# A change to a kernel

A Trainium2 kernel in raw Bass for eight cores. Each change is traced through the code before it is run; then its result is given, and at the end why.

## The inputs

From the reference program:

~~~python
kernel_name = 'mk_seq_preln_d1_jaxref_1024_5deb16'
def setup_inputs(seed: int = 0):
    np.random.seed(seed)
    _w = jnp.asarray
    def _L0_attn_setup():
        import jax, jax.numpy as jnp
        import numpy as np
        HEAD_SIZE = 64
        key = jax.random.key(seed)
        ks = jax.random.split(key, 5)
        B, N, D, H, E, O = (2, 2048, 1024, 16, HEAD_SIZE, 1024)
        return {'query': jax.random.normal(ks[0], (B, N, D), dtype=jnp.float32), 'Wq': jax.random.normal(ks[1], (H, D, E), dtype=jnp.float32) / np.sqrt(D), 'Wk': jax.random.normal(ks[2], (H, D, E), dtype=jnp.float32) / np.sqrt(D), 'Wv': jax.random.normal(ks[3], (H, D, E), dtype=jnp.float32) / np.sqrt(D), 'Wp': jax.random.normal(ks[4], (H * E, O), dtype=jnp.float32) / np.sqrt(H * E), 'bp': jnp.zeros((O,), dtype=jnp.float32)}
    _L0_attn_in = _L0_attn_setup()
    def _L0_ffn_setup():
        import jax, jax.numpy as jnp
        import numpy as np
        THRESHOLD = 0.1
        key = jax.random.key(seed)
        k1, k2, k3 = jax.random.split(key, 3)
        B, S, D, E = (4, 4096, 1024, 8)
        inputs = jax.random.normal(k1, (B, S, D), dtype=jnp.float32)
        gate_w = jax.random.normal(k2, (D, E), dtype=jnp.float32) * 0.02
        gate_b = jnp.zeros((E,), dtype=jnp.float32)
        expert_w = jax.random.normal(k3, (E, D, D), dtype=jnp.float32) * 0.02
        expert_b = jnp.zeros((E, D), dtype=jnp.float32)
        return {'inputs': inputs, 'gate_w': gate_w, 'gate_b': gate_b, 'expert_w': expert_w, 'expert_b': expert_b}
    _L0_ffn_in = _L0_ffn_setup()
    _d = {
        "L0_attn_query": _L0_attn_in["query"],
        "L0_attn_Wq": _L0_attn_in["Wq"],
        "L0_attn_Wk": _L0_attn_in["Wk"],
        "L0_attn_Wv": _L0_attn_in["Wv"],
        "L0_attn_Wp": _L0_attn_in["Wp"],
        "L0_attn_bp": _L0_attn_in["bp"],
        "L0_ffn_gate_w": _L0_ffn_in["gate_w"],
        "L0_ffn_gate_b": _L0_ffn_in["gate_b"],
        "L0_ffn_expert_w": _L0_ffn_in["expert_w"],
        "L0_ffn_expert_b": _L0_ffn_in["expert_b"],
    }
    _x0 = _d["L0_attn_query"]
    _d["L0_attn_query"] = jax.random.normal(jax.random.fold_in(jax.random.key(seed), 1), (4, 4096, 1024), dtype=_x0.dtype)
    del _x0
    return _d
~~~

## The kernel

This version passes the check below. Parts that the changes do not touch are left out, as marked.

~~~python
import numpy as np
from contextlib import ExitStack
import concourse.bass as bass
import concourse.mybir as mybir
from concourse.bass_utils import run_bass_kernel_spmd
F32 = mybir.dt.float32
BF16 = mybir.dt.bfloat16
AF = mybir.ActivationFunctionType
ALU = mybir.AluOpType
AX = mybir.AxisListType.X
CFG_FULL = dict(D=1024, H=16, NSEQ=4096, QH=2048, NE=8)
def build_program(cfg):
    D, H, NSEQ, QH, NE = (cfg[k] for k in ("D", "H", "NSEQ", "QH", "NE"))
    DC = D // 128
    NP = H // 2
    NT = QH // 128
    TB = 512
    NTB = NSEQ // TB
    NQB = QH // TB
    NCH = NSEQ // 128
    NB = NP * NQB
    NS = NB * NCH
    NTASK = NE * 2
    NOST = 4
    NEST = 4
    nc = bass.Bass(trn_type="TRN2", target_bir_lowering=False)
    def dram_in(name, shape):
        return nc.dram_tensor(name, shape, F32, kind="ExternalInput").ap()
# ... lines 29 to 39 left out
    y = nc.dram_tensor("y", [QH, D], F32, kind="ExternalOutput").ap()
    Kd = nc.dram_tensor("Kd", [NP, 128, 2, NSEQ], BF16, kind="Internal").ap()
    Qd = nc.dram_tensor("Qd", [NP, 128, 2, QH], BF16, kind="Internal").ap()
    Vd = nc.dram_tensor("Vd", [NP, 128, NCH, 256], BF16, kind="Internal").ap()
    es = ExitStack()
    with es:
        def sb(name, shape, dt=F32):
            return es.enter_context(nc.sbuf_tensor(name, shape, dt))
# ... lines 48 to 51 left out
        rec = sb("rec", [128, 8])
# ... lines 53 to 64 left out
        K1 = 1024
        def at(name, off, shape, dt=F32):
            return nc.alloc_sbuf_tensor_at(name, shape, dt, offset=base + off)
        VW = 130
        kb = [at("kb%d" % i, 65 * K1 // 2 * i, [128, 2 * NSEQ], BF16) for i in range(2)]
        vb = [at("vb%d" % i, 65 * K1 // 2 * i + 16 * K1, [128, NCH * 2 * VW], BF16) for i in range(2)]
        qb_ = [at("qb%d" % i, 65 * K1 + 2 * K1 * i, [128, 2 * TB], BF16) for i in range(3)]
        pb = [at("pb%d" % i, 71 * K1 + 6 * K1 * i, [128, 2048], BF16) for i in range(4)]
        pl = [at("pl%d" % i, 75 * K1 + 6 * K1 * i, [128, 1024], BF16) for i in range(4)]
        ev = at("ev", 95 * K1, [128, 8 * 129])
        onr = at("onr", 99 * K1 + 512, [128, TB])
        wpst = at("wpst", 101 * K1 + 512, [128, TB])
        oh = at("oh", 104 * K1, [128, NP * QH], BF16)
        ol = at("ol", 136 * K1, [128, NP * QH], BF16)
        wph = at("wph", 168 * K1, [128, DC * D], BF16)
        wpl = at("wpl", 184 * K1, [128, DC * D], BF16)
        wkh = at("wkh", 32 * K1 + 512, [128, DC * D], BF16)
        wkl = at("wkl", 48 * K1 + 512, [128, DC * D], BF16)
# ... lines 83 to 91 left out
        WPLACE = (184, 188, 16, 20, 24, 28)
        wst = [at("wst%d" % i, o * K1, [128, D]) for i, o in enumerate(WPLACE)]
        NW = len(WPLACE)
# ... lines 95 to 106 left out
        sT = at("sT", 194 * K1, [128, NT * 128], BF16)
        xh2 = at("xh2", 104 * K1, [128, DC * QH], BF16)
        xl2 = at("xl2", 136 * K1, [128, DC * QH], BF16)
        def psum(on, name, w):
            return on.enter_context(nc.psum_tensor(name, [128, w], F32))
        with ExitStack() as e1:
            psG = [psum(e1, "psG%d" % i, 512) for i in range(4)]
            psT = [psum(e1, "psT%d" % i, 1024) for i in range(2)]
        with ExitStack() as e1:
            psO = [psum(e1, "psO%d" % i, 512) for i in range(3)]
            psR = psum(e1, "psR", 512)
            psS = [psum(e1, "psS%d" % i, 1024) for i in range(2)]
        with ExitStack() as e1:
            psX = psum(e1, "psX", 1024)
            psM = psum(e1, "psM", 512)
            psE = psum(e1, "psE", 512)
            psP = [psum(e1, "psP%d" % i, 1024) for i in range(2)]
        def sm(name):
            return es.enter_context(nc.semaphore(name))
        tTr, tG, tS, tP, tB, tPj, tGm, tSt, tBe, tY = (
            sm(n) for n in ("tTr", "tG", "tS", "tP", "tB", "tPj", "tGm", "tSt", "tBe", "tY"))
        aRs, aHi, aW, aG, aE, aV, aO, aWp, aGe, aSc, aEw, aBp, aBe = (
            sm(n) for n in ("aRs", "aHi", "aW", "aG", "aE", "aV", "aO", "aWp", "aGe", "aSc", "aEw", "aBp", "aBe"))
        vIn, vSt, vLn, vLo, vW, vG, vP, vV, vN, vO, vWp, vOn = (
            sm(n) for n in ("vIn", "vSt", "vLn", "vLo", "vW", "vG", "vP", "vV", "vN", "vO", "vWp", "vOn"))
        vX, vZ, vS, vSh, vBp, vBk, vBe, vEw, vY = (
            sm(n) for n in ("vX", "vZ", "vS", "vSh", "vBp", "vBk", "vBe", "vEw", "vY"))
        dC, dP0, dP7, dBp, dBe, dO, dWp = (sm(n) for n in ("dC", "dP0", "dP7", "dBp", "dBe", "dO", "dWp"))
        dI = sm("dI")
        dXp = [sm("dXp%d" % i) for i in range(4)]
        dX = [sm("dX%d" % i) for i in range(2)]
        dW = [sm("dW%d" % i) for i in range(NW)]
        dS = [sm("dS%d" % i) for i in range(NOST)]
        dKV = [sm("dKV%d" % i) for i in range(2)]
        dQ = [sm("dQ%d" % i) for i in range(3)]
        dR = [sm("dR%d" % i) for i in range(2)]
        dE = [sm("dE%d" % i) for i in range(NEST)]
        block = es.enter_context(nc.Block())
        def gens(tb):
            out = [("k", p) for p in range(NP)]
            if tb < NQB:
                out += [("q", p) for p in range(NP)]
            return out + [("v", (h, t)) for h in range(2) for t in range(4)]
        def first_gen(tb):
            return 24 * min(tb, NQB) + 16 * max(tb - NQB, 0)
        NG = first_gen(NTB)
        NLN = NSEQ // 128
        def side(tb, j):
            i = j - 8 if tb == 0 else j
            return (4 * (tb + 1) + i // 4, i % 4) if tb + 1 < NTB and 0 <= i < 16 else (None, None)
        def weight_chunks(tb, j):
            if tb > 0 or j < 4 or j >= 16:
                return range(0)
            return range(2 * j, 2 * j + 2) if j < 8 else range(j + 8, j + 9)
        def x_place(L):
            if L < 4:
                return xpro[L], dXp[L], 16
            return xst[L % 2], dX[L % 2], 16 * ((L - 4) // 2 + 1)
        WSRC = [wk] * 8 + [wq] * 8 + [wv] * 8
        WHI = [wkh] * 8 + [wqh] * 8 + [wvh] * 8
        WLO = [wkl] * 8 + [wql] * 8 + [wvl] * 8
        def wcols(q):
            c = q % 8
            return slice(c * D, (c + 1) * D)
        def xt_half(buf, L, h):
            return bass.AP(buf[(L // 4) % 2], h * 4 * TB + (L % 4) * 128, [[DC * TB, 128], [TB, 4], [1, 128]])
        def x2_half(buf, t, h):
            return bass.AP(buf, h * 4 * QH + t * 128, [[DC * QH, 128], [QH, 4], [1, 128]])
        def out_parts(g, kind):
            o = ost[g % NOST]
            if kind == "v":
                return tuple(bass.AP(o, z, [[2 * TB, 128], [128, 8], [1, 64]]) for z in (64, 0))
            return o[:, 0:TB], o[:, TB:2 * TB]
        def ph(b, s, t):
            i = s * TB + t * 128
            return pb[b][:, 2 * i + 1:2 * (i + 128):2]
        def regions():
            return [(r // 2, r % 2, r // 3, r % 3 * 129) for r in range(8)]
        def values_of(b, c0, c1):
            return bass.AP(vb[b], c0 * 2 * VW, [[NCH * 2 * VW, 128], [VW, 2 * (c1 - c0)], [1, 128]])
        BW = (387, 387, 258)
        def steps_after(B):
            return (B + 1) * NCH
        def sync_prog(e):
            def x_tile(L):
                x, sem, _ = x_place(L)
                if L >= 6:
                    e.wait_ge(vLn, L - 1)
                e.dma_start(x[:, :], xin[L * 128:(L + 1) * 128, :]).then_inc(sem, 16)
            def w_chunk(q):
                c = q % 8
                if q >= NW:
                    e.wait_ge(vW, q - NW + 1)
                e.dma_start(wst[q % NW][:, :], WSRC[q][c * 128:(c + 1) * 128, :]).then_inc(dW[q % NW], 16)
            x_tile(0)
# ... lines 202 to 214 left out
            def first_pair(tb, sem):
                e.dma_start(kb[0][:, :].rearrange("p (z n) -> p z n", z=2)[:, :, tb * TB:(tb + 1) * TB],
                            Kd[0, :, :, tb * TB:(tb + 1) * TB]).then_inc(sem, 16)
                e.dma_start(values_of(0, tb * 4, tb * 4 + 4),
                            Vd[0, :, tb * 4:(tb + 1) * 4, :].rearrange("p c (h f) -> p (c h) f", h=2)).then_inc(sem, 16)
            def stored(g):
                for s in range(NOST):
                    n = (g - s) // NOST + 1
                    if n > 0:
                        e.wait_ge(dS[s], 16 * n)
            def q_block(B):
                p, qb = divmod(B, NQB)
                b = B % 3
                if B >= 3:
                    e.wait_ge(tS, (B - 2) * NCH)
                e.dma_start(qb_[b][:, :].rearrange("p (z n) -> p z n", z=2),
                            Qd[p, :, :, qb * TB:(qb + 1) * TB]).then_inc(dQ[b], 16)
            for tb in range(NTB):
                g0 = first_gen(tb)
                for j, (kind, k) in enumerate(gens(tb)):
                    g = g0 + j
                    L, phase = side(tb, j)
                    if phase == 2 and L + 1 < NLN:
                        x_tile(L + 1)
                    for q in weight_chunks(tb, j):
                        if q + NW < len(WSRC):
                            w_chunk(q + NW)
                    e.wait_ge(vG, g + 1)
                    o = ost[g % NOST]
                    if kind == "v":
# ... lines 245 to 265 left out
            for B in range(NB):
                p, qb = divmod(B, NQB)
                if qb == 0 and p + 1 < NP:
                    if p == 0:
                        e.wait_ge(tG, NG)
                    else:
                        e.wait_ge(tP, NQB * NCH * p)
                    e.dma_start(kb[(p + 1) % 2][:, :].rearrange("p (z n) -> p z n", z=2),
                                Kd[p + 1, :, :, :]).then_inc(dKV[(p + 1) % 2], 16)
                    e.dma_start(values_of((p + 1) % 2, 0, NCH),
                                Vd[p + 1, :, :, :].rearrange("p c (h f) -> p (c h) f", h=2)).then_inc(dKV[(p + 1) % 2], 16)
                if B + 2 < NB:
                    q_block(B + 2)
                if 8 <= B < 24:
                    i = B - 8
                    if i >= 1:
                        e.wait_ge(vWp, i)
                    c, h = divmod(i, 2)
                    e.dma_start(wpst[:, :], wp[c * 128:(c + 1) * 128, h * TB:(h + 1) * TB]).then_inc(dWp, 16)
            def res_tile(t):
                e.dma_start(acc[:, t * D:(t + 1) * D], xin[t * 128:(t + 1) * 128, :]).then_inc(dR[t // 8], 16)
            e.wait_ge(tP, NQB * NCH * (NP - 1))
            for t in range(8):
                res_tile(t)
            e.wait_ge(tP, NS)
            for t in range(8, NT):
                res_tile(t)
            def expert_chunk(ti, c):
                ei, h = divmod(ti, 2)
                n = ti * DC + c
                if n >= NEST:
                    e.wait_ge(vEw, n - NEST + 1)
                e.dma_start(est[n % NEST][:, :], we[ei, c * 128:(c + 1) * 128, h * TB:(h + 1) * TB]).then_inc(dE[n % NEST], 16)
# ... lines 299 to 315 left out
        def y_tile(e, ti, t):
            h = ti % 2
            e.wait_ge(vY, ti * NT + t + 1)
            e.dma_start(y[t * 128:(t + 1) * 128, h * TB:(h + 1) * TB],
                        acc[:, t * D + h * TB:t * D + (h + 1) * TB]).then_inc(dO, 16)
        def tensor_prog(e):
            def mm3(out, lh, ll, rh, rl, start, stop):
                e.matmul(out, lh, rh, start=start, stop=False)
                e.matmul(out, lh, rl, start=False, stop=False)
                return e.matmul(out, ll, rh, start=False, stop=stop)
            def transposes(L):
                e.wait_ge(vLn, L + 1)
                if L >= 2:
                    e.wait_ge(vLo, 2 * (L - 1))
                for h in range(2):
                    for j in range(4):
                        c = h * 4 + j
                        r = e.transpose(psT[L % 2][:, c * 128:(c + 1) * 128],
                                        lnx[L % 2][:, c * 128:(c + 1) * 128], ident[:, :])
                    r.then_inc(tTr, 1)
            def project(tb, j, kind, k):
# ... lines 337 to 339 left out
                if g >= 4:
                    e.wait_ge(vG, g - 3)
                if j == 0 and tb > 0:
                    e.wait_ge(vLo, 8 * (tb + 1))
                for c in range(DC):
                    if tb == 0 and j in (8, 16):
                        e.wait_ge(vW, j + c + 1)
                    if kind == "v":
                        h, t = k
# ... lines 349 to 357 left out
            def first_keys():
                e.wait_ge(vLo, 8)
                for c in range(DC):
                    e.wait_ge(vW, c + 1)
                    xs = slice(c * TB, (c + 1) * TB)
                    for p in range(4):
                        ws = slice(c * D + p * 128, c * D + (p + 1) * 128)
                        r = mm3(psG[p][:, :], wkh[:, ws], wkl[:, ws], xth[0][:, xs], xtl[0][:, xs],
                                c == 0, c == DC - 1)
                        if c == DC - 1:
                            r.then_inc(tG, 1)
# ... lines 369 to 376 left out
                    L, phase = side(tb, j)
                    if phase == 2:
                        transposes(L)
            def scores(n):
                B, c = divmod(n, NCH)
                p, qb = divmod(B, NQB)
                if n >= 2:
                    e.wait_ge(aE, n - 1)
                if c == 0:
                    e.wait_ge(dQ[B % 3], 16 * (B // 3 + 1))
                    if qb == 0:
                        if p == 0:
                            e.wait_ge(dP0, 32 * (NTB - 1))
                        else:
                            e.wait_ge(dKV[p % 2], 32 * ((p - 1) // 2 + 1) if p % 2 else 32 * (p // 2))
                if n == NCH - 4:
                    e.wait_ge(dP7, 32)
                k, q = kb[p % 2], qb_[B % 3]
                for i, (zk, zq) in enumerate(((0, 0), (0, 1), (1, 0))):
                    for s in range(2):
                        rows = slice(64 * s, 64 * s + 64)
                        r = e.matmul(psS[n % 2][:, s * 512:(s + 1) * 512],
                                     k[rows, zk * NSEQ + c * 128:zk * NSEQ + (c + 1) * 128],
                                     q[rows, zq * TB:(zq + 1) * TB], start=(i == 0), stop=(i == 2))
                r.then_inc(tS, 1)
            def values(n):
                B, c = divmod(n, NCH)
                v = vb[(B // NQB) % 2]
                b = n % 4
                e.wait_ge(vP, n + 1)
                if n == 0:
                    e.wait_ge(vG, NG)
                    e.wait_ge(vOn, 1)
                if c == 0 and B == NQB:
                    e.wait_ge(vOn, 2)
                for t, s, bank, col in regions():
                    if c == 0 and B >= 1 and col == 0:
                        if bank < 2:
                            e.wait_ge(aV, 2 * (B - 1) + bank + 1)
                        else:
                            e.wait_ge(vV, B)
                    o = (2 * c + s) * VW
                    i = s * TB + t * 128
                    e.matmul(psO[bank][:, col:col + 129], ph(b, s, t), v[:, o:o + 129],
                             start=(c == 0 and col == 0), stop=False)
                    r = e.matmul(psO[bank][:, col + 64:col + 129], pl[b][:, i:i + 128], v[:, o + 64:o + 129],
                                 start=False, stop=(c == NCH - 1 and col + 129 == BW[bank]))
                r.then_inc(tP, 1)
            def turn(B):
                e.wait_ge(vN, 2 * (B + 1))
                if B >= 1:
                    e.wait_ge(vO, 2 * B)
                for t in range(4):
                    r = e.transpose(psR[:, t * 128:(t + 1) * 128], onr[:, t * 128:(t + 1) * 128], ident[:, :])
                r.then_inc(tB, 1)
            for k in range(NS // 2):
                scores(2 * k)
                scores(2 * k + 1)
                B, r = divmod(2 * k, NCH)
                if r == 12 and B >= 1:
                    turn(B - 1)
                if k >= 1:
                    values(2 * k - 2)
                    values(2 * k - 1)
            values(NS - 2)
            values(NS - 1)
            turn(NB - 1)
            def project_out(t):
                ps = psP[t % 2]
                if t >= 2:
                    e.wait_ge(vX, t - 1)
                else:
                    e.wait_ge(aE, NS)
                if t == 0:
                    e.wait_ge(vWp, 16)
                if t % 4 == 0:
                    e.wait_ge(vO, 2 * (NB - NQB + t // 4 + 1))
                for p in range(NP):
                    os = slice(p * QH + t * 128, p * QH + (t + 1) * 128)
                    for h in range(2):
                        ws = slice(p * D + h * TB, p * D + (h + 1) * TB)
                        mm3(ps[:, h * TB:(h + 1) * TB], oh[:, os], ol[:, os], wph[:, ws], wpl[:, ws],
                            p == 0, False)
                for h in range(2):
                    r = e.matmul(ps[:, h * TB:(h + 1) * TB], onesk[:, :], bpk[:, h * TB:(h + 1) * TB],
                                 start=False, stop=True)
                r.then_inc(tPj, 1)
            def transposes2(t):
                L = NLN + t
                e.wait_ge(vLn, L + 1)
                if t >= 1:
                    e.wait_ge(vLo, 2 * L)
                else:
                    e.wait_ge(aV, 2 * NB)
                for h in range(2):
                    for j in range(4):
                        c = h * 4 + j
                        r = e.transpose(psX[:, c * 128:(c + 1) * 128], ln2[t % 2][:, c * 128:(c + 1) * 128],
                                        ident[:, :])
                    r.then_inc(tTr, 1)
            def gate(t):
                e.wait_ge(vLo, 2 * (NLN + t + 1))
                if t == 0:
                    e.wait_ge(vV, NB)
                for c in range(DC):
                    xs = slice(c * QH + t * 128, c * QH + (t + 1) * 128)
                    r = mm3(psM[:, t * NE:(t + 1) * NE], xh2[:, xs], xl2[:, xs], gwh[:, c * NE:(c + 1) * NE],
                            gwl[:, c * NE:(c + 1) * NE], c == 0, c == DC - 1)
                r.then_inc(tGm, 1)
            def gates_turned(t):
                if t == 0:
                    e.wait_ge(vSh, 1)
                    e.wait_ge(vO, 2 * NB)
                if t >= 2:
                    e.wait_ge(aSc, t - 1)
                e.matmul((psM, psE)[t % 2][:, 128:256], s128[:, t * 128:(t + 1) * 128],
                         identb[:, :], start=True, stop=True).then_inc(tSt, 1)
            def expert_bias(h, t):
                n = h * NT + t
                if n == 0:
                    e.wait_ge(aSc, NT)
                    e.wait_ge(vBk, 2)
                else:
                    e.wait_ge(vBe, n)
                e.matmul(psE[:, :], sT[:, t * 128:(t + 1) * 128], bek[:, h * TB:(h + 1) * TB],
                         start=True, stop=True).then_inc(tBe, 1)
            def expert_tile(ti, t):
# ... lines 504 to 512 left out
                if ti == 0:
                    e.wait_ge(vLo, 2 * (NLN + t + 1))
                for c in range(DC):
                    xs = slice(c * QH + t * 128, c * QH + (t + 1) * 128)
# ... lines 517 to 535 left out
        def scalar_prog(a):
            def root(L):
                a.wait_ge(vSt, L + 1)
                a.activation(stats[:, 3:4], stats[:, 2:3], AF.Sqrt).then_inc(aRs, 1)
            def upper(L):
                for h in range(2):
                    a.wait_ge(tTr, 2 * L + h + 1)
                    a.copy(xt_half(xth, L, h), psT[L % 2][:, h * 512:(h + 1) * 512]).then_inc(aHi, 1)
            def weight(q):
                a.wait_ge(dW[q % NW], 16 * (q // NW + 1))
                a.copy(WHI[q][:, wcols(q)], wst[q % NW][:, :]).then_inc(aW, 1)
            def small_upper():
                a.wait_ge(dC, 32)
                a.copy(gwh[:, :], gstg[:, :]).then_inc(aBp, 1)
                a.copy(identb[:, :], ident[:, :]).then_inc(aBp, 1)
                a.wait_ge(dBp, 32)
                for r in (0, 32):
                    a.copy(bph[r:r + 1, :], bp32[r:r + 1, :]).then_inc(aBp, 1)
            a.wait_ge(dI, 16)
            for L in range(4):
# ... lines 556 to 561 left out
            for tb in range(NTB):
                for j, (kind, k) in enumerate(gens(tb)):
# ... lines 564 to 571 left out
                    if kind == "v":
                        src = src.rearrange("t (p f) -> t p f", p=8)
                    a.copy(hi, src).then_inc(aG, 1)
                    if tb == 1 and j == 2:
                        small_upper()
# ... lines 577 to 579 left out
                    elif phase == 3:
                        if j == 3 and tb >= 1:
                            a.wait_ge(tG, first_gen(tb))
                        upper(L)
            def expo(n):
                a.wait_ge(tS, n + 1)
                if n >= 4:
                    a.wait_ge(tP, n - 3)
                a.activation(pb[n % 4].bitcast(F32)[:, :], psS[n % 2][:, :], AF.Exp,
                             bias=negs[:, 0:1], scale=0.125).then_inc(aE, 1)
            def take_out(B):
                a.wait_ge(tP, steps_after(B))
                if B >= 1:
                    a.wait_ge(vN, 2 * B)
                for i in range(2):
                    a.copy(ev[:, i * 387:(i + 1) * 387], psO[i][:, 0:387]).then_inc(aV, 1)
            def out_upper(B):
                p, qb = divmod(B, NQB)
                a.wait_ge(tB, B + 1)
                a.copy(oh[:, p * QH + qb * TB:p * QH + (qb + 1) * TB], psR[:, :]).then_inc(aO, 1)
            def proj_weight(i):
                c, h = divmod(i, 2)
                a.wait_ge(dWp, 16 * (i + 1))
                a.copy(wph[:, c * D + h * TB:c * D + (h + 1) * TB], wpst[:, :]).then_inc(aWp, 1)
            a.wait_ge(vIn, 1)
            for n in range(NS):
                B, c = divmod(n, NCH)
                expo(n)
                if B >= 1 and c == 1:
                    take_out(B - 1)
                if B >= 1 and c == 14:
                    out_upper(B - 1)
                if 8 <= B < 24 and c == 24:
                    proj_weight(B - 8)
            take_out(NB - 1)
            out_upper(NB - 1)
            def upper2(t):
                for h in range(2):
                    a.wait_ge(tTr, 2 * (NLN + t) + h + 1)
                    if h == 0:
                        a.wait_ge(tPj, t + 1)
                    a.copy(x2_half(xh2, t, h), psX[:, h * 512:(h + 1) * 512]).then_inc(aHi, 1)
            def gate_exp():
                a.wait_ge(vZ, 1)
                a.activation(gex[:, :], gkp[:, :], AF.Exp).then_inc(aGe, 1)
            def gates_out(t):
                a.wait_ge(tSt, t + 1)
                a.copy(sT[:, t * 128:(t + 1) * 128],
                       (psM, psE)[t % 2][:, 128:256]).then_inc(aSc, 1)
            def bias_upper():
                a.wait_ge(dBe, 48)
                a.wait_ge(vBk, 1)
                for r in (0, 32, 64):
                    a.copy(bek[r:r + NE, :], be32[r:r + NE, :]).then_inc(aBe, 1)
            def expert_weight(ti, c):
                n = ti * DC + c
                sl = ti % 2
                a.wait_ge(dE[n % NEST], 16 * (n // NEST + 1))
                if c == 0:
                    if ti == 0:
                        a.wait_ge(tP, NS)
                    elif ti == 1:
                        a.wait_ge(tPj, NT)
                    else:
                        a.wait_ge(tY, NT * (ti - 1))
                a.copy(weh[sl][:, c * TB:(c + 1) * TB], est[n % NEST][:, :]).then_inc(aEw, 1)
            for i in range(NT + 1):
                if i < NT:
# ... lines 648 to 663 left out
        def vector_prog(v):
            def statistics(L, x):
                for h in range(2):
                    v.bn_stats(bst[:, 6 * h:6 * h + 6], x[:, h * 512:(h + 1) * 512])
                v.drain()
                v.bn_aggr(stats[:, 0:2], bst[:, :])
                v.drain()
                v.tensor_add(stats[:, 4:5], stats[:, 1:2], eps[:, :])
                v.drain()
                v.reciprocal(stats[:, 2:3], stats[:, 4:5]).then_inc(vSt, 1)
            def normalize(L, x, out):
                v.wait_ge(aRs, L + 1)
                v.scalar_tensor_tensor(stats[:, 5:6], stats[:, 0:1], -1.0, stats[:, 3:4], ALU.mult, ALU.mult)
                v.drain()
                v.tensor_scalar(out, x, stats[:, 3:4], stats[:, 5:6], ALU.mult, ALU.add).then_inc(vLn, 1)
            def stats_x(L):
                x, sem, there = x_place(L)
                v.wait_ge(sem, there)
                v.drain()
                statistics(L, x[:, :])
            def norm_x(L):
                if L >= 2:
                    v.wait_ge(tTr, 2 * (L - 1))
                normalize(L, x_place(L)[0][:, :], lnx[L % 2][:, :])
            def lower(L):
                for h in range(2):
                    v.wait_ge(aHi, 2 * L + h + 1)
                    v.tensor_tensor(xt_half(xtl, L, h), psT[L % 2][:, h * 512:(h + 1) * 512],
                                    xt_half(xth, L, h), ALU.subtract).then_inc(vLo, 1)
            def weight(q):
                v.wait_ge(aW, q + 1)
                v.tensor_tensor(WLO[q][:, wcols(q)], wst[q % NW][:, :], WHI[q][:, wcols(q)],
                                ALU.subtract).then_inc(vW, 1)
            v.memset(eps[:, :], 1e-5)
            v.memset(negs[:, :], -16.0)
            v.memset(onesk[:, :], 1.0)
            v.memset(bpk[:, :], 0.0).then_inc(vIn, 1)
            def small_lower():
                v.wait_ge(aBp, 4)
                v.tensor_tensor(gwl[:, :], gstg[:, :], gwh[:, :], ALU.subtract)
                v.drain()
                v.tensor_copy(bpk[0:1, :], bph[0:1, :])
                v.tensor_tensor(bpk[32:33, :], bp32[32:33, :], bph[32:33, :], ALU.subtract).then_inc(vBp, 1)
                v.drain()
                v.memset(bass.AP(vb[0], 128, [[NCH * 2 * VW, 128], [VW, 2 * NCH], [1, 1]]), 1.0).then_inc(vOn, 1)
            stats_x(0)
            norm_x(0)
# ... lines 711 to 724 left out
            for tb in range(NTB):
                for j, (kind, k) in enumerate(gens(tb)):
# ... lines 727 to 733 left out
                    v.wait_ge(aG, g + 1)
                    v.tensor_tensor(lo, src, hi, ALU.subtract).then_inc(vG, 1)
                    if tb == 1 and j == 2:
                        small_lower()
                    L, phase = side(tb, j)
                    if phase == 0:
                        stats_x(L)
                    elif phase == 1:
                        norm_x(L)
                    elif phase == 3:
                        lower(L)
            def split(n):
                b = n % 4
                v.wait_ge(aE, n + 1)
                v.tensor_tensor(pl[b][:, :], pb[b].bitcast(F32)[:, :], pb[b][:, 1:2048:2],
                                ALU.subtract).then_inc(vP, 1)
            def take_out(B):
                v.wait_ge(tP, steps_after(B))
                v.tensor_copy(ev[:, 774:1032], psO[2][:, 0:258]).then_inc(vV, 1)
            def part(i, o):
                return bass.AP(ev, i * 4 * 129 + o, [[8 * 129, 128], [129, 4], [1, 64]])
            def block_half(i):
                return onr[:, i * 256:(i + 1) * 256].rearrange("p (r f) -> p r f", r=4)
            def add_parts(B, i):
                if i == 0:
                    v.wait_ge(aV, 2 * (B + 1))
                    if B >= 1:
                        v.wait_ge(tB, B)
                    v.drain()
                    v.reciprocal(rec[:, :], bass.AP(ev, 128, [[8 * 129, 128], [129, 8], [1, 1]]))
                v.tensor_tensor(block_half(i), part(i, 0), part(i, 64), ALU.add)
            def scale_out(B, i):
                v.drain()
                v.tensor_tensor(block_half(i), block_half(i),
                                bass.AP(rec, i * 4, [[8, 128], [1, 4], [0, 64]]), ALU.mult).then_inc(vN, 1)
            def out_lower(B, i):
                p, qb = divmod(B, NQB)
                o = p * QH + qb * TB + i * 256
                v.wait_ge(aO, B + 1)
                v.tensor_tensor(ol[:, o:o + 256], psR[:, i * 256:(i + 1) * 256], oh[:, o:o + 256],
                                ALU.subtract).then_inc(vO, 1)
            def proj_weight(i):
                c, h = divmod(i, 2)
                ws = slice(c * D + h * TB, c * D + (h + 1) * TB)
                v.wait_ge(aWp, i + 1)
                v.tensor_tensor(wpl[:, ws], wpst[:, :], wph[:, ws], ALU.subtract).then_inc(vWp, 1)
            v.wait_ge(tG, NG)
            v.memset(bass.AP(vb[1], 128, [[NCH * 2 * VW, 128], [VW, 2 * NCH], [1, 1]]), 1.0).then_inc(vOn, 1)
            for n in range(NS):
                B, c = divmod(n, NCH)
                split(n)
                if B >= 1:
                    if c == 1:
                        take_out(B - 1)
                    if c in (3, 5):
                        add_parts(B - 1, c // 5)
                    if c in (7, 9):
                        scale_out(B - 1, c // 9)
                    if c in (16, 18):
                        out_lower(B - 1, c // 18)
                if 8 <= B < 24 and c == 25:
                    proj_weight(B - 8)
            take_out(NB - 1)
            for i in range(2):
                add_parts(NB - 1, i)
            for i in range(2):
                scale_out(NB - 1, i)
            for i in range(2):
                out_lower(NB - 1, i)
            def add_proj(t):
                o = acc[:, t * D:(t + 1) * D]
                if t % 8 == 0:
                    v.wait_ge(dR[t // 8], 16 * 8)
                v.wait_ge(tPj, t + 1)
                v.tensor_tensor(o, o, psP[t % 2][:, :], ALU.add).then_inc(vX, 1)
            def lower2(t):
                for h in range(2):
                    v.wait_ge(aHi, 2 * (NLN + t) + h + 1)
                    v.tensor_tensor(x2_half(xl2, t, h), psX[:, h * 512:(h + 1) * 512], x2_half(xh2, t, h),
                                    ALU.subtract).then_inc(vLo, 1)
            def by_tile(x, k=0):
                return bass.AP(x, k * NT, [[4 * NT, 128], [1, NT], [0, NE]])
            def grid(x):
                return x[:, :].rearrange("p (t g) -> p t g", t=NT)
            def gate_logits():
                v.wait_ge(tGm, NT)
                v.tensor_tensor(grid(gkp), psM[:, 0:NT * NE].rearrange("p (t g) -> p t g", t=NT),
                                bass.AP(gbr, 0, [[NE, 128], [0, NT], [1, NE]]), ALU.add)
                v.drain()
                v.reduce_max(gsm[:, 0:NT], grid(gkp), axis=AX)
                v.drain()
                v.tensor_tensor(grid(gkp), grid(gkp), by_tile(gsm), ALU.subtract).then_inc(vZ, 1)
# ... lines 826 to 842 left out
            def gate_parts():
                def part(r):
                    return bass.AP(s128, r, [[NT * 128, 128], [128, NT], [1, NE]])
                v.tensor_copy(part(0), grid(s_all))
                v.tensor_copy(part(32), grid(s_all))
                v.drain()
                v.tensor_tensor(part(64), grid(s_all), part(0), ALU.subtract).then_inc(vSh, 1)
            def bias_lower():
                v.wait_ge(aBe, 3)
                v.tensor_tensor(bek[32:32 + NE, :], be32[32:32 + NE, :], bek[32:32 + NE, :],
                                ALU.subtract).then_inc(vBk, 1)
            def add_expert_bias(h, t):
                n = h * NT + t
                o = acc[:, t * D + h * TB:t * D + (h + 1) * TB]
                v.wait_ge(tBe, n + 1)
                v.drain()
                v.tensor_tensor(o, o, psE[:, :], ALU.add).then_inc(vBe, 1)
            def expert_weight(ti, c):
                n = ti * DC + c
                sl = ti % 2
                v.wait_ge(aEw, n + 1)
                v.tensor_tensor(wel[sl][:, c * TB:(c + 1) * TB], est[n % NEST][:, :],
                                weh[sl][:, c * TB:(c + 1) * TB], ALU.subtract).then_inc(vEw, 1)
            def add_expert(ti, t):
                ei, h = divmod(ti, 2)
                n = ti * NT + t
                o = acc[:, t * D + h * TB:t * D + (h + 1) * TB]
                v.wait_ge(tY, n + 1)
                v.scalar_tensor_tensor(o, psP[(n // 2) % 2][:, (n % 2) * 512:(n % 2 + 1) * 512],
                                       s_all[:, t * NE + ei:t * NE + ei + 1], o,
                                       ALU.mult, ALU.add).then_inc(vY, 1)
            for i in range(NT + 1):
                if i < NT:
# ... lines 876 to 906 left out
def _prep_inputs(cfg, L0_attn_query, Wq, Wk, Wv, Wp, bp, gate_w, gate_b,
                 expert_w, expert_b):
    D, H, NSEQ, QH, NE = (cfg["D"], cfg["H"], cfg["NSEQ"], cfg["QH"], cfg["NE"])
    NP = H // 2
    x = np.ascontiguousarray(np.asarray(L0_attn_query, dtype=np.float32))
    B = x.shape[0]
# ... lines 913 to 946 left out
def kernel(L0_attn_query, L0_attn_Wq, L0_attn_Wk, L0_attn_Wv, L0_attn_Wp,
# ... lines 948 to 955 left out
    B, NSEQ, D, QH = 4, cfg["NSEQ"], cfg["D"], cfg["QH"]
# ... lines 957 to 962 left out
~~~

## The check

Each version is built for the chip and then run in the instruction-level simulator with its race detector on. The run must end, and the outputs must be finite and agree with the reference within bounds. A version can fail by a data race, a semaphore race, a deadlock, NaN or inf, wrong values, a read of memory that it has not written, or a refusal by the build. The simulator fills memory that was never written with NaN and refuses most reads of bytes that still belong to an earlier tile.

## Change 1, to the kernel above

~~~diff
--- before.py
+++ after.py
@@ -68,12 +68,13 @@
         VW = 130
         kb = [at("kb%d" % i, 65 * K1 // 2 * i, [128, 2 * NSEQ], BF16) for i in range(2)]
         vb = [at("vb%d" % i, 65 * K1 // 2 * i + 16 * K1, [128, NCH * 2 * VW], BF16) for i in range(2)]
-        qb_ = [at("qb%d" % i, 65 * K1 + 2 * K1 * i, [128, 2 * TB], BF16) for i in range(3)]
-        pb = [at("pb%d" % i, 71 * K1 + 6 * K1 * i, [128, 2048], BF16) for i in range(4)]
-        pl = [at("pl%d" % i, 75 * K1 + 6 * K1 * i, [128, 1024], BF16) for i in range(4)]
-        ev = at("ev", 95 * K1, [128, 8 * 129])
-        onr = at("onr", 99 * K1 + 512, [128, TB])
-        wpst = at("wpst", 101 * K1 + 512, [128, TB])
+        qb_ = [at("qb%d" % i, 65 * K1 + 2 * K1 * i, [128, 2 * TB], BF16) for i in range(2)]
+        NPB = 5
+        pb = [at("pb%d" % i, 69 * K1 + 6 * K1 * i, [128, 2048], BF16) for i in range(NPB)]
+        pl = [at("pl%d" % i, 73 * K1 + 6 * K1 * i, [128, 1024], BF16) for i in range(NPB)]
+        ev = at("ev", 99 * K1, [128, 8 * 65])
+        onr = at("onr", 101 * K1 + 256, [128, TB])
+        wpst = at("wpst", 202 * K1, [128, TB])
         oh = at("oh", 104 * K1, [128, NP * QH], BF16)
         ol = at("ol", 136 * K1, [128, NP * QH], BF16)
         wph = at("wph", 168 * K1, [128, DC * D], BF16)
@@ -113,9 +114,10 @@
             psG = [psum(e1, "psG%d" % i, 512) for i in range(4)]
             psT = [psum(e1, "psT%d" % i, 1024) for i in range(2)]
         with ExitStack() as e1:
-            psO = [psum(e1, "psO%d" % i, 512) for i in range(3)]
-            psR = psum(e1, "psR", 512)
-            psS = [psum(e1, "psS%d" % i, 1024) for i in range(2)]
+            psO = [psum(e1, "psO%d" % i, 512) for i in range(2)]
+            psS2 = psum(e1, "psS2", 1024)
+            psS = [psum(e1, "psS%d" % i, 1024) for i in range(2)] + [psS2]
+            psR = psS2
         with ExitStack() as e1:
             psX = psum(e1, "psX", 1024)
             psM = psum(e1, "psM", 512)
@@ -127,8 +129,8 @@
             sm(n) for n in ("tTr", "tG", "tS", "tP", "tB", "tPj", "tGm", "tSt", "tBe", "tY"))
         aRs, aHi, aW, aG, aE, aV, aO, aWp, aGe, aSc, aEw, aBp, aBe = (
             sm(n) for n in ("aRs", "aHi", "aW", "aG", "aE", "aV", "aO", "aWp", "aGe", "aSc", "aEw", "aBp", "aBe"))
-        vIn, vSt, vLn, vLo, vW, vG, vP, vV, vN, vO, vWp, vOn = (
-            sm(n) for n in ("vIn", "vSt", "vLn", "vLo", "vW", "vG", "vP", "vV", "vN", "vO", "vWp", "vOn"))
+        vIn, vSt, vLn, vLo, vW, vG, vP, vN, vO, vWp, vOn = (
+            sm(n) for n in ("vIn", "vSt", "vLn", "vLo", "vW", "vG", "vP", "vN", "vO", "vWp", "vOn"))
         vX, vZ, vS, vSh, vBp, vBk, vBe, vEw, vY = (
             sm(n) for n in ("vX", "vZ", "vS", "vSh", "vBp", "vBk", "vBe", "vEw", "vY"))
         dC, dP0, dP7, dBp, dBe, dO, dWp = (sm(n) for n in ("dC", "dP0", "dP7", "dBp", "dBe", "dO", "dWp"))
@@ -138,7 +140,7 @@
         dW = [sm("dW%d" % i) for i in range(NW)]
         dS = [sm("dS%d" % i) for i in range(NOST)]
         dKV = [sm("dKV%d" % i) for i in range(2)]
-        dQ = [sm("dQ%d" % i) for i in range(3)]
+        dQ = [sm("dQ%d" % i) for i in range(2)]
         dR = [sm("dR%d" % i) for i in range(2)]
         dE = [sm("dE%d" % i) for i in range(NEST)]
         block = es.enter_context(nc.Block())
@@ -181,10 +183,18 @@
             i = s * TB + t * 128
             return pb[b][:, 2 * i + 1:2 * (i + 128):2]
         def regions():
-            return [(r // 2, r % 2, r // 3, r % 3 * 129) for r in range(8)]
+            return [(r // 2, r % 2, r // 4, r % 4 * 65) for r in range(8)]
         def values_of(b, c0, c1):
             return bass.AP(vb[b], c0 * 2 * VW, [[NCH * 2 * VW, 128], [VW, 2 * (c1 - c0)], [1, 128]])
-        BW = (387, 387, 258)
+        BATCH = (3, 3, 3, 3, 2, 3, 3, 3, 3, 3, 3)
+        TURN = 4
+        start = [sum(BATCH[:i]) for i in range(len(BATCH))]
+        place = [i for w in BATCH for i in range(w)]
+        def last_user(n):
+            for m in range(n - 1, max(n - 6, -1), -1):
+                if place[m % NCH] == place[n % NCH]:
+                    return m
+            return None
         def steps_after(B):
             return (B + 1) * NCH
         def sync_prog(e):
@@ -224,9 +234,9 @@
                         e.wait_ge(dS[s], 16 * n)
             def q_block(B):
                 p, qb = divmod(B, NQB)
-                b = B % 3
-                if B >= 3:
-                    e.wait_ge(tS, (B - 2) * NCH)
+                b = B % 2
+                if B >= 2:
+                    e.wait_ge(tS, (B - 1) * NCH)
                 e.dma_start(qb_[b][:, :].rearrange("p (z n) -> p z n", z=2),
                             Qd[p, :, :, qb * TB:(qb + 1) * TB]).then_inc(dQ[b], 16)
             for tb in range(NTB):
@@ -380,10 +390,15 @@
             def scores(n):
                 B, c = divmod(n, NCH)
                 p, qb = divmod(B, NQB)
-                if n >= 2:
-                    e.wait_ge(aE, n - 1)
+                m = last_user(n)
+                if m is not None:
+                    e.wait_ge(aE, m + 1)
+                if n == 2:
+                    e.wait_ge(vG, NG)
+                if B >= 1 and c == start[TURN + 1] + 2:
+                    e.wait_ge(vO, 2 * B)
                 if c == 0:
-                    e.wait_ge(dQ[B % 3], 16 * (B // 3 + 1))
+                    e.wait_ge(dQ[B % 2], 16 * (B // 2 + 1))
                     if qb == 0:
                         if p == 0:
                             e.wait_ge(dP0, 32 * (NTB - 1))
@@ -391,18 +406,18 @@
                             e.wait_ge(dKV[p % 2], 32 * ((p - 1) // 2 + 1) if p % 2 else 32 * (p // 2))
                 if n == NCH - 4:
                     e.wait_ge(dP7, 32)
-                k, q = kb[p % 2], qb_[B % 3]
+                k, q = kb[p % 2], qb_[B % 2]
                 for i, (zk, zq) in enumerate(((0, 0), (0, 1), (1, 0))):
                     for s in range(2):
                         rows = slice(64 * s, 64 * s + 64)
-                        r = e.matmul(psS[n % 2][:, s * 512:(s + 1) * 512],
+                        r = e.matmul(psS[place[c]][:, s * 512:(s + 1) * 512],
                                      k[rows, zk * NSEQ + c * 128:zk * NSEQ + (c + 1) * 128],
                                      q[rows, zq * TB:(zq + 1) * TB], start=(i == 0), stop=(i == 2))
                 r.then_inc(tS, 1)
             def values(n):
                 B, c = divmod(n, NCH)
                 v = vb[(B // NQB) % 2]
-                b = n % 4
+                b = n % NPB
                 e.wait_ge(vP, n + 1)
                 if n == 0:
                     e.wait_ge(vG, NG)
@@ -411,35 +426,34 @@
                     e.wait_ge(vOn, 2)
                 for t, s, bank, col in regions():
                     if c == 0 and B >= 1 and col == 0:
-                        if bank < 2:
-                            e.wait_ge(aV, 2 * (B - 1) + bank + 1)
-                        else:
-                            e.wait_ge(vV, B)
+                        e.wait_ge(aV, 2 * (B - 1) + bank + 1)
                     o = (2 * c + s) * VW
                     i = s * TB + t * 128
-                    e.matmul(psO[bank][:, col:col + 129], ph(b, s, t), v[:, o:o + 129],
+                    e.matmul(psO[bank][:, col:col + 65], ph(b, s, t), v[:, o + 64:o + 129],
                              start=(c == 0 and col == 0), stop=False)
-                    r = e.matmul(psO[bank][:, col + 64:col + 129], pl[b][:, i:i + 128], v[:, o + 64:o + 129],
-                                 start=False, stop=(c == NCH - 1 and col + 129 == BW[bank]))
+                    e.matmul(psO[bank][:, col:col + 64], ph(b, s, t), v[:, o:o + 64],
+                             start=False, stop=False)
+                    r = e.matmul(psO[bank][:, col:col + 65], pl[b][:, i:i + 128], v[:, o + 64:o + 129],
+                                 start=False, stop=(c == NCH - 1 and col == 195))
                 r.then_inc(tP, 1)
             def turn(B):
                 e.wait_ge(vN, 2 * (B + 1))
-                if B >= 1:
-                    e.wait_ge(vO, 2 * B)
+                e.wait_ge(aE, min((B + 1) * NCH + start[TURN], NS))
                 for t in range(4):
                     r = e.transpose(psR[:, t * 128:(t + 1) * 128], onr[:, t * 128:(t + 1) * 128], ident[:, :])
                 r.then_inc(tB, 1)
-            for k in range(NS // 2):
-                scores(2 * k)
-                scores(2 * k + 1)
-                B, r = divmod(2 * k, NCH)
-                if r == 12 and B >= 1:
-                    turn(B - 1)
-                if k >= 1:
-                    values(2 * k - 2)
-                    values(2 * k - 1)
-            values(NS - 2)
-            values(NS - 1)
+            for B in range(NB):
+                for i, w in enumerate(BATCH):
+                    n = B * NCH + start[i]
+                    for m in range(n, n + w):
+                        scores(m)
+                    if i == TURN and B >= 1:
+                        turn(B - 1)
+                    if n > 0:
+                        for m in range(n - BATCH[i - 1], n):
+                            values(m)
+            for m in range(NS - BATCH[-1], NS):
+                values(m)
             turn(NB - 1)
             def project_out(t):
                 ps = psP[t % 2]
@@ -477,7 +491,7 @@
             def gate(t):
                 e.wait_ge(vLo, 2 * (NLN + t + 1))
                 if t == 0:
-                    e.wait_ge(vV, NB)
+                    e.wait_ge(vO, 2 * NB)
                 for c in range(DC):
                     xs = slice(c * QH + t * 128, c * QH + (t + 1) * 128)
                     r = mm3(psM[:, t * NE:(t + 1) * NE], xh2[:, xs], xl2[:, xs], gwh[:, c * NE:(c + 1) * NE],
@@ -583,20 +597,20 @@
                         upper(L)
             def expo(n):
                 a.wait_ge(tS, n + 1)
-                if n >= 4:
-                    a.wait_ge(tP, n - 3)
-                a.activation(pb[n % 4].bitcast(F32)[:, :], psS[n % 2][:, :], AF.Exp,
+                if n >= NPB:
+                    a.wait_ge(tP, n - NPB + 1)
+                a.activation(pb[n % NPB].bitcast(F32)[:, :], psS[place[n % NCH]][:, :], AF.Exp,
                              bias=negs[:, 0:1], scale=0.125).then_inc(aE, 1)
             def take_out(B):
                 a.wait_ge(tP, steps_after(B))
                 if B >= 1:
                     a.wait_ge(vN, 2 * B)
                 for i in range(2):
-                    a.copy(ev[:, i * 387:(i + 1) * 387], psO[i][:, 0:387]).then_inc(aV, 1)
+                    a.copy(ev[:, i * 260:(i + 1) * 260], psO[i][:, 0:260]).then_inc(aV, 1)
             def out_upper(B):
                 p, qb = divmod(B, NQB)
                 a.wait_ge(tB, B + 1)
-                a.copy(oh[:, p * QH + qb * TB:p * QH + (qb + 1) * TB], psR[:, :]).then_inc(aO, 1)
+                a.copy(oh[:, p * QH + qb * TB:p * QH + (qb + 1) * TB], psR[:, 0:TB]).then_inc(aO, 1)
             def proj_weight(i):
                 c, h = divmod(i, 2)
                 a.wait_ge(dWp, 16 * (i + 1))
@@ -605,9 +619,9 @@
             for n in range(NS):
                 B, c = divmod(n, NCH)
                 expo(n)
-                if B >= 1 and c == 1:
+                if B >= 1 and c == BATCH[0] - 1:
                     take_out(B - 1)
-                if B >= 1 and c == 14:
+                if B >= 1 and c == start[TURN] + 1:
                     out_upper(B - 1)
                 if 8 <= B < 24 and c == 24:
                     proj_weight(B - 8)
@@ -743,28 +757,19 @@
                     elif phase == 3:
                         lower(L)
             def split(n):
-                b = n % 4
+                b = n % NPB
                 v.wait_ge(aE, n + 1)
                 v.tensor_tensor(pl[b][:, :], pb[b].bitcast(F32)[:, :], pb[b][:, 1:2048:2],
                                 ALU.subtract).then_inc(vP, 1)
-            def take_out(B):
-                v.wait_ge(tP, steps_after(B))
-                v.tensor_copy(ev[:, 774:1032], psO[2][:, 0:258]).then_inc(vV, 1)
-            def part(i, o):
-                return bass.AP(ev, i * 4 * 129 + o, [[8 * 129, 128], [129, 4], [1, 64]])
-            def block_half(i):
-                return onr[:, i * 256:(i + 1) * 256].rearrange("p (r f) -> p r f", r=4)
-            def add_parts(B, i):
+            def scale_out(B, i):
                 if i == 0:
                     v.wait_ge(aV, 2 * (B + 1))
                     if B >= 1:
                         v.wait_ge(tB, B)
+                    v.reciprocal(rec[:, :], bass.AP(ev, 64, [[8 * 65, 128], [65, 8], [1, 1]]))
                     v.drain()
-                    v.reciprocal(rec[:, :], bass.AP(ev, 128, [[8 * 129, 128], [129, 8], [1, 1]]))
-                v.tensor_tensor(block_half(i), part(i, 0), part(i, 64), ALU.add)
-            def scale_out(B, i):
-                v.drain()
-                v.tensor_tensor(block_half(i), block_half(i),
+                v.tensor_tensor(onr[:, i * 256:(i + 1) * 256].rearrange("p (r f) -> p r f", r=4),
+                                bass.AP(ev, i * 260, [[8 * 65, 128], [65, 4], [1, 64]]),
                                 bass.AP(rec, i * 4, [[8, 128], [1, 4], [0, 64]]), ALU.mult).then_inc(vN, 1)
             def out_lower(B, i):
                 p, qb = divmod(B, NQB)
@@ -783,19 +788,13 @@
                 B, c = divmod(n, NCH)
                 split(n)
                 if B >= 1:
-                    if c == 1:
-                        take_out(B - 1)
-                    if c in (3, 5):
-                        add_parts(B - 1, c // 5)
-                    if c in (7, 9):
-                        scale_out(B - 1, c // 9)
-                    if c in (16, 18):
-                        out_lower(B - 1, c // 18)
+                    if c in (5, 8):
+                        scale_out(B - 1, c // 8)
+                    if c == start[TURN] + 1:
+                        for i in range(2):
+                            out_lower(B - 1, i)
                 if 8 <= B < 24 and c == 25:
                     proj_weight(B - 8)
-            take_out(NB - 1)
-            for i in range(2):
-                add_parts(NB - 1, i)
             for i in range(2):
                 scale_out(NB - 1, i)
             for i in range(2):
~~~

### Trace

1. Diff hunks in order.
 - Layout: `qb_` goes from 3 buffers to 2. `pb`/`pl` go from 4 to `NPB = 5`, starting at 69K. `ev` shrinks to 8*65 at 99K, `onr` moves to 101K+256, and `wpst` moves to 202K.
 - PSUM: `psO` goes from 3 to 2, `psS` from 2 to 3, and `psR` is now an alias of `psS2`.
 - Semaphores: `vV` is removed; `dQ` goes from 3 to 2.
 - Helpers: `regions` packs 4 regions of 65 columns per bank. New: `BATCH`, `TURN`, `start`, `place`, `last_user`.
 - `q_block`: modulus 2, wait `tS >= (B - 1) * NCH`.
 - `scores`, `values`, `turn` and the main tensor loop work in batches; `gate` waits on `vO`.
 - Scalar: `expo`, `take_out`, `out_upper` and their positions.
 - Vector: `split` modulus 5; `take_out` and `add_parts` are removed; `scale_out` reads `ev`; `out_lower` runs at c = 13.

2. SBUF places.
 - `qb_` covers 65K to 69K. `pb4` starts at 93K and `pl4` ends at 99K.
 - `ev` is 2080 bytes and ends at 101K+32. `onr` ends at 103K+256, below `oh` at 104K.
 - `wpst` covers 202K to 204K; `wpl` ends at 200K and `sT` at 198K.
 - Some overlay buffers and `base` are in left-out lines, so an overlap with those cannot be settled. The printed names do not overlap in the attention phase.

3. PSUM places.
 - `psO` takes banks 0 and 1, `psS2` 2 and 3, `psS0` 4 and 5, `psS1` 6 and 7: eight banks in all.
 - Does `psS2` collide with `psG[2]`/`psG[3]` of the earlier phase? `if n == 2: e.wait_ge(vG, NG)` comes before its first write, and the last `vG` follows the Scalar copy through `aG`. Closed.
 - Afterwards `psM` is bank 2, and `gate` waits `vO >= 2*NB`, after the last reads of `psR`. `psX` (0, 1) waits `aV >= 2*NB`, and `psP` waits `aE >= NS`.

4. Batch tables.
 - `BATCH` sums to 12 + 2 + 18 = 32 = NCH. `start` is 0, 3, 6, 9, 12, 14, 17, 20, 23, 26, 29.
 - `place` is 0,1,2 four times, then 0,1, then 0,1,2 six times.
 - `last_user` looks back to n-5. For c = 16 (place 2) it finds c = 11, exactly n-5. For c = 14 it finds 12; for c = 0 of a later block it finds c = 29. For n = 0, 1, 2 it returns None. Each score tile therefore waits for the exponent that last read its banks.

5. `psR` inside `psS2`.
 - In block B, `turn(B-1)` waits `aE >= 32B + 12`, so `expo` at c = 11, the last reader of place 2, has finished.
 - The next writer of place 2 is c = 16, with `e.wait_ge(vO, 2 * B)`; `out_lower(B-1)` raises `vO` to 2B and itself waits `aO >= B`. Both readers are done by then. Closed on data.

6. Can that `vO` wait hang the Tensor queue?
 - `out_lower` runs after `split` at c = 13, which needs `expo` at c = 13, which needs `tP >= 32B + 9`, that is `values` at c = 8. Those were issued in batch 3.
 - `turn` needs `vN >= 2B`, from `scale_out` at c = 5 and 8, which needs `aV >= 2B`, from `take_out` after `expo` at c = 2. That needs values c = 29 to 31 of block B-1, issued after scores 0 to 2 of block B. No cycle.

7. Five exponent buffers.
 - `expo(n)` waits `tP >= n - 4`, so `values(n-5)` has finished reading `pb[n % 5]`; `values` itself waited for `split` through `vP`.
 - Middle batch, start s: `scores(s+5)` needs `expo(s+2)`, which needs `values(s-3)`, issued already. No cycle.

8. `values` arithmetic.
 - Only col 0 of each bank has `start`. The Trainium skill's PSUM page says such a matmul clears the written-bits of the whole bank, so the other regions overwrite at their first write and accumulate later.
 - Columns 64 to 128 of `v`, with the ones column, go to 65 outputs; columns 0 to 63 are added to the first 64. The denominator at column 64 gets the `ph` and `pl` sums. `ev` offsets 65*r and 64 agree with the copies of 260 columns.

9. `scale_out` on Vector.
 - `reciprocal` writes `rec`, then `v.drain()`, then the read of `rec`.
 - Is the previous block's read of `rec` finished, with the leading drain gone? `tB >= B` follows `turn(B-1)`, which waited `vN >= 2B`, raised by that read. Closed.

10. `q_block` on the Sync queue. Data first: block B uses `qb_[B % 2]`, last read by block B-2, whose scores end at `tS = (B-1)*32`. The wait protects the buffer, and `dQ[B % 2] >= 16*(B//2 + 1)` counts correctly.

11. Does the later wait hold back anything behind it on Sync? The loop is unchanged: `if B + 2 < NB: q_block(B + 2)`, then `if 8 <= B < 24:` the load of `wpst` with `.then_inc(dWp, 16)`.
 - Old `q_block(B + 2)` waited for `tS >= B*32`, all scores of block B-1. New code waits for `tS >= (B+1)*32`, all scores of block B itself.
 - Trip B = 0: `q_block(2)` waits `tS >= 32`; nothing in block 0 needs a later Sync instruction.
 - Trip B = 4: the `kb[0]` load waits `tP >= 128`, whose values come after scores 128 to 130. Block 4's queries were issued at trip 2. It proceeds.
 - Trip B = 8: `q_block(10)` waits `tS >= 9*32 = 288`. Only after that is the first `wpst` load (i = 0) issued.

12. Who needs that load within block 8?
 - Scalar: `if 8 <= B < 24 and c == 24: proj_weight(B - 8)`, placed after `expo(n)` for n = 256 + 24 = 280. It executes `a.wait_ge(dWp, 16 * (i + 1))`, here `dWp >= 16`.
 - `expo(281)` follows it on the same queue, so `aE` stays at 281.
 - Tensor: batch 9 starts at c = 26. Scores c = 27 (place 1) need c = 24, so `aE >= 281`: met. Scores c = 28 (place 2) need `expo` of c = 25, so `aE >= 282`: never met.
 - `tS` counts scores through index 256 + 27, so it stops at 284, below 288.

13. The cycle: Sync waits for `tS >= 288`; Tensor waits for `aE >= 282`; Scalar waits for `dWp >= 16`; that increment stands behind Sync's wait. No other printed line raises `dWp`. Some Sync lines are left out, but the loop lines involved are all printed and the diff does not touch them.

14. Remaining places. The removed `vV` has no printed user left; `values` and `gate` use `aV` and `vO`. The last `turn` waits `aE >= min(1036, 1024)`, which is met.

15. Weighing: the PSUM aliasing and batching hold. The two-buffer query ring moves Sync's wait one block later, ahead of the projection-weight load that the same block consumes at c = 24. It stops on every schedule at block 8. An overlap of `wpst` with an unseen buffer is only possible, and its load is never reached. The forecast is a hang.

Verdict before the run: it deadlocks (chance of passing: 3 in 100).

### Result

The version deadlocked.

~~~text
DeadlockException: Deadlock detected!
simulate(): machine quiescent with 5 timeline(s) still parked — deadlock:
  Core 0: PE waits for ACT, ACT waits for SP, SP waits for PE.
  Core 0: PE is stuck at I-14452 (EventSemaphore, just before kernel.py:413): aE (Sem114) is 281 and must be >= 282. ACT I-48030 (Activation, kernel.py:602) would add 1, but comes 4 instructions after I-48026, where ACT is stuck; 742 more instructions would add to it.
  Core 0: ACT is stuck at I-48026 (EventSemaphore, just before kernel.py:617): dWp (Sem149) is 0 and must be >= 16. SP I-630 (DMACopy, kernel.py:294) would add 16, but comes 2 instructions after I-628, where SP is stuck; 15 more instructions would add to it.
  Core 0: SP is stuck at I-628 (EventSemaphore, just before kernel.py:240): tS (Sem102) is 284 and must be >= 288. PE I-14458 (Matmult, kernel.py:413) would add 1, but comes 6 instructions after I-14452, where PE is stuck; 739 more instructions would add to it.
  Core 0: PL is stuck at I-55471 (EventSemaphore): barrier_Pool_Activation_PE_DVE_SP_gather (Sem96) is 0 and must be >= 4. ACT I-55462 (Drain, just after kernel.py:659) would add 1, but comes 2829 instructions after I-48026, where ACT is stuck; 3 more instructions would add to it.
  Core 0: DVE is stuck at I-52484 (EventSemaphore, just before kernel.py:762): aE (Sem114) is 281 and must be >= 282. ACT I-48030 (Activation, kernel.py:602) would add 1, but comes 4 instructions after I-48026, where ACT is stuck; 742 more instructions would add to it.
~~~

## Why change 1 failed

Another version passed the same check. Against the failing version:

~~~diff
--- before.py
+++ after.py
@@ -284,14 +284,14 @@
                                 Kd[p + 1, :, :, :]).then_inc(dKV[(p + 1) % 2], 16)
                     e.dma_start(values_of((p + 1) % 2, 0, NCH),
                                 Vd[p + 1, :, :, :].rearrange("p c (h f) -> p (c h) f", h=2)).then_inc(dKV[(p + 1) % 2], 16)
-                if B + 2 < NB:
-                    q_block(B + 2)
                 if 8 <= B < 24:
                     i = B - 8
                     if i >= 1:
                         e.wait_ge(vWp, i)
                     c, h = divmod(i, 2)
                     e.dma_start(wpst[:, :], wp[c * 128:(c + 1) * 128, h * TB:(h + 1) * TB]).then_inc(dWp, 16)
+                if B + 2 < NB:
+                    q_block(B + 2)
             def res_tile(t):
                 e.dma_start(acc[:, t * D:(t + 1) * D], xin[t * 128:(t + 1) * 128, :]).then_inc(dR[t // 8], 16)
             e.wait_ge(tP, NQB * NCH * (NP - 1))
~~~

The change cuts the query ring to two buffers, so `q_block` now waits `e.wait_ge(tS, (B - 1) * NCH)`. In trip B = 8 of the Sync loop, `q_block(B + 2)` is `q_block(10)` and waits `tS >= 288`, all scores of block 8. The first `wpst` load, which raises `dWp`, stands behind it on the same queue.

Block 8 itself needs that load. Scalar runs `proj_weight(0)` after `expo(280)` and waits `dWp >= 16`, so `aE` stays at 281. Tensor's scores(284), c = 28 on place 2, needs the exponent of c = 25: `aE >= 282`. `tS` therefore stops at 284. The message prints these values and the ring PE, ACT, SP; DVE, in `split`, waits for the same `aE`.

In the kernel before the change, three buffers made the same call wait only `tS >= 256`, which block 7's scores meet.

The repair issues the `wpst` load before `q_block(B + 2)`. In trip 8 it then waits for no score of block 8 beyond the first batch (the `kb` load ahead of it waits `tP >= 256`, met by values issued after scores 256 to 258), and for later i its own wait is `vWp >= i`, raised in the previous block. This cures the cycle.

The rule comes from the code: each wait precedes, on an in-order instruction stream, the increment that another engine needs. The cycle lies in the program's own semaphore counts, so a chip would hang too; no chip run is shown.

The trace in hindsight. The forecast was right. Steps 11 to 13 decided it: the waits 288, 282 and 16, and the stopped counts 284 and 281, all agree with the message.

Step 4's "for c = 0 of a later block it finds c = 29" holds: the window reaches back to n-5, and c = 31, 30, 29, 28, 27 have places 2, 1, 0, 2, 1, so c = 29 is found.

Steps 2 and 15 leave open overlaps with unseen buffers; the failing run stops before `wpst` is loaded. The passing version keeps the printed layout, so the check found no failure from it.

To carry over. When a buffer ring in a hand-synchronised kernel is shortened, recompute the refill's wait for the trip in which it is issued, and check whether any later instruction on that queue feeds work that must finish before that wait can be met.
